# Graph encoder: edge-count adjacency, normalised layers, residual decoder, SAGE layers

A Trainium2 kernel in raw Bass, and a series of changes to it. Each change is traced through the code, then its result is given.

The kernel runs four blocks in turn, for the graph, the encoder, the decoder and the SAGE layers, over 1250 nodes held as ten tiles of 125 rows. The graph block counts edges into an adjacency held on chip, while the Scalar and Vector engines normalise pairs of input tiles and the Tensor engine accumulates in eight PSUM banks. Float32 matmul operands are split into high and low halves, and three of the four half products are summed. The decoder rotates two `y` and `z` buffers and three `xo` buffers through sync loads, Pool additions, Vector arithmetic and Scalar activations. Hand-written semaphore counts order every engine and transfer.

## The inputs

The reference program's inputs, by name, type and shape:

~~~text
x: float32 [1250, 1024]
src: int32 [20000]
dst: int32 [20000]
L0_gnn_ln_in_g: float32 [1024]
L0_gnn_ln_in_b: float32 [1024]
L0_gnn_W1: float32 [1024, 512]
L0_gnn_b1: float32 [512]
L0_gnn_W2: float32 [512, 256]
L0_gnn_b2: float32 [256]
L0_gnn_layer_Wa: float32 [3, 256, 256]
L0_gnn_layer_ba: float32 [3, 256]
L0_gnn_layer_Wb: float32 [3, 256, 256]
L0_gnn_layer_bb: float32 [3, 256]
L0_gnn_layer_ng: float32 [3, 256]
L0_gnn_layer_nb: float32 [3, 256]
L0_gnn_Wd1: float32 [256, 512]
L0_gnn_bd1: float32 [512]
L0_gnn_Wd2: float32 [512, 1024]
L0_gnn_bd2: float32 [1024]
L0_gnn_out_g: float32 [1024]
L0_gnn_out_b: float32 [1024]
L1_gnn_W_self0: float32 [1024, 1024]
L1_gnn_W_neigh0: float32 [1024, 1024]
L1_gnn_b0: float32 [1024]
L1_gnn_W_self1: float32 [1024, 1024]
L1_gnn_W_neigh1: float32 [1024, 1024]
L1_gnn_b1: float32 [1024]
~~~

## The kernel

This version passes the check below. Parts that the changes do not touch are left out, as marked.

~~~python
import concourse.bass as bass
from concourse import mybir
ALU = mybir.AluOpType
ACT = mybir.ActivationFunctionType
AX = mybir.AxisListType
F32 = mybir.dt.float32
F32R = mybir.dt.float32r
BF16 = mybir.dt.bfloat16
F16 = mybir.dt.float16
I32 = mybir.dt.int32
N, E = 1250, 20000
D, H, B, LAYERS = 1024, 512, 256, 3
NT = 125
T = N // NT
EC = 125
C = E // EC
PAIRS = T // 2
KD, KH, KB = D // 128, H // 128, B // 128
CH = 418
NCH = -(-N // CH)
NW = CH * NCH
EPS = 1e-5
HALVES = ((0, 0), (0, 1), (1, 0))
EXACT_COUNTS = 2 ** 12
EP = 80
DW = 50
WINDOWS = N // DW
KEYS = DW * T
GROUP = 2 * NT // DW
STATIC = 7
VISITS = STATIC + 1
VW = WINDOWS * VISITS
def raw(ap):
    return ap.bitcast(F32)
class Map:
    def __init__(self, nc, start):
        self.nc, self.at = nc, start
    def __call__(self, name, shape, dt):
# ... lines 39 to 43 left out
        return t
def newton_rstd(dve, done, count, rstd, var_eps, root, scratch):
    dve.reciprocal(rstd, root).then_inc(done, 1)
    dve.wait_ge(done, count + 1)
    dve.tensor_tensor(scratch, rstd, rstd, ALU.mult).then_inc(done, 1)
    dve.wait_ge(done, count + 2)
    dve.tensor_tensor(scratch, scratch, var_eps, ALU.mult).then_inc(done, 1)
    dve.wait_ge(done, count + 3)
    dve.tensor_scalar(scratch, scratch, -0.5, 1.5, ALU.mult, ALU.add).then_inc(done, 1)
    dve.wait_ge(done, count + 4)
    dve.tensor_tensor(rstd, rstd, scratch, ALU.mult).then_inc(done, 1)
    dve.wait_ge(done, count + 5)
def carry_waits(eng, carried):
    eng.sem_inc(carried, 1)
def norm_stats(dve, step, count, stats, mean_var, var_eps, var_ready, halves, carried):
    for h, half in enumerate(halves):
        dve.bn_stats(stats[:, h, :], half).then_inc(step, 1)
    dve.wait_ge(step, count + len(halves))
    carry_waits(dve, carried)
    dve.bn_aggr(mean_var, stats).then_inc(step, 1)
    dve.wait_ge(step, count + len(halves) + 1)
    dve.tensor_scalar(var_eps, mean_var[:, 1:2], EPS, None, ALU.add).then_inc(var_ready, 1)
def norm_shift(dve, shift, mean_var, rstd, norm_ready):
# ... lines 67 to 73 left out
def graph_block(nc, block, sem, io, s):
    RING, HT, NE = 12, T // 2, NT + 1
# ... lines 76 to 121 left out
    var_eps, root, rstd, shift, scratch = [at(n, [128, 2], F32) for n in ("var_eps", "root", "rstd", "shift", "scratch")]
    trips_i = at("trips_i", [128, PAIRS], I32)
    iota = at("iota", [128, KEYS], F16)
    assert at.at <= nc.sbuf_usable_end, at.at - nc.sbuf_usable_end
# ... lines 126 to 128 left out
    dst_f, src_f, part = at("dst_f", [128, 2, EC], F32), at("src_f", [128, 2, EC], F32), at("edge_part", [128, 2, EC], F32)
    table = at("range_table", [128, 4 + 2 * C], F32)
    edge_max = at("edge_max", [128, 2, 2], F32)
    diag = at("diag", [128, 2, 2, EP], F32)
    weighted = at("weighted", [128, 2, C], F32)
    reach = at("reach", [128, 2], F32)
    cols = at("range_cols", [128, 2], F32)
    row = at("range_row", [128, 3 * PAIRS + WINDOWS], F32)
    trips = at("trips", [128, PAIRS], F32)
    pick = at("pick", [128, 2, VW], F32)
    assert at.at <= s.wide_at + 8 * NW * KH
    ps_counts, ps_x, ps_z1 = s.banks[0:GROUP], s.banks[5:7], [s.banks[b] for b in (7, 5, 6, 7)]
    def node_cols(p, n=2):
        return slice(2 * p * NT, 2 * p * NT + n * NT)
    def rows_slot(p, u):
        return 1 if u else 2 * (p % 2)
    def tile_halves(p):
        return [(0, 2 * p), (1, 2 * p + 1)] if p % 2 == 0 else [(1, 2 * p), (0, 2 * p + 1)]
    def window_visits(p):
        return slice(p * GROUP, (p + 1) * GROUP)
    @block.sync
    def _(sp):
        sp.dma_start(dst_i[0:EP, :, :].rearrange("p j e -> p (j e)"), io["dst_chunks"]).then_inc(dst_in, 16)
        sp.dma_start(s.ident[:, :], io["ident"]).then_inc(table_in, 16)
        sp.dma_start(table[0:EP, :], io["range_table"]).then_inc(table_in, 16)
        sp.dma_start(src_i[0:EP, :, :].rearrange("p j e -> p (j e)"), io["src_chunks"]).then_inc(src_in, 16)
        sp.dma_start(visit_ids[0:1, :, :].rearrange("p g v -> p (g v)"), io["visit_ids"]).then_inc(visit_in, 16)
        sp.dma_start(iota[:, :], io["iota"]).then_inc(visit_in, 16)
        sp.dma_start(offsets[:, :, :, :].rearrange("p q g v -> p (q g v)"), io["key_offsets"].to_broadcast([128, 2 * VW]))\
          .then_inc(visit_in, 16)
        for to, name in ((s.ln_gb[:, :, :], "ln_gb"), (s.biases[:, :], "biases")):
            sp.dma_start(to, io[name]).then_inc(consts_in, 16)
        for n in range(KD // 2 + 1):
            unit = io["W1_pairs"][n, :, :] if n < KD // 2 else io["w_units"][0, :, :]
            sp.dma_start(w_f32[n][:, :], unit).then_inc(w_in[min(n // 2, 1)], 16)
        def load_rows(p):
            for u in range(2):
                sp.wait_ge(xhat_ready, 2 * p + u - 1)
                t = 2 * p + u
                sp.dma_start(x_rows[u][:, :], io["x"][t * NT:t * NT + 128, :]).then_inc(x_in[u], 16)
        load_rows(1)
        for p in range(PAIRS):
            if p + 2 < PAIRS:
                load_rows(p + 2)
            sp.wait_ge(counts_out, 2 * GROUP * (p + 1))
            if p >= 2:
                sp.wait_ge(eye_added, 2 * (p - 1))
            for t in (2 * p, 2 * p + 1):
                sp.dma_start(io["at_dram"][t, :, :, :], raw(s.at_[:, :, t * NT:(t + 1) * NT])).then_inc(at_stored[p % 2], 16)
        s.at_landed = [(at_stored[u], 32 * ((PAIRS + 1 - u) // 2)) for u in range(2)]
    @block.scalar
    def _(act):
        def take_root(p):
            act.wait_ge(var_ready, p + 1)
            act.activation(root[0:NT, :], var_eps[0:NT, :], ACT.Sqrt).then_inc(root_ready, 1)
        def normalize(p, u):
            t = 2 * p + u
            act.wait_ge(norm_ready, p + 1)
            act.wait_ge(x_in[u], 16 * (p + 1))
            if p > 0:
                act.wait_ge(xhat_read, t - 1)
            act.activation(xhat[u][0:NT, :], x_rows[u][0:NT, :], ACT.Identity, bias=shift[0:NT, u:u + 1],
                           scale=rstd[0:NT, u:u + 1]).then_inc(xhat_ready, 1)
        def affine(p, u):
            t = 2 * p + u
            act.wait_ge(xhat_read, t + 1)
            if t > 0:
                act.wait_ge(xt_split, t)
            for k in range(KD):
                act.activation(xt_f32[:, k, :], ps_x[k // 4][:, (k % 4) * NT:(k % 4 + 1) * NT], ACT.Identity,
                               bias=s.ln_gb[:, 1, k:k + 1], scale=s.ln_gb[:, 0, k:k + 1]).then_inc(xt_affine, 1)
            act.wait_ge(xt_affine, KD * (t + 1))
            if p + u > 1:
                act.wait_ge(z1_mm, KH * (p + u - 1))
            act.activation(xt[:, rows_slot(p, u), 0, :, 0:NT], xt_f32[:, :, :], ACT.Copy).then_inc(xt_hi, 1)
        def w1_high(n):
            hi = (w1[:, 0, 2 * n:2 * n + 2, :].rearrange("p k m -> p (k m)") if n < KD // 2 else s.wring[:, 0, 0, :])
            act.wait_ge(w_in[min(n // 2, 1)], 32 + 16 * min(n // 2, 1))
            act.activation(hi, w_f32[n][:, :], ACT.Copy).then_inc(w_hi, 1)
        def read_counts(p):
            with act.Fori(0, 2) as i:
                for j in range(GROUP):
                    g = GROUP * p + j
                    act.wait_ge(hot_free, GROUP * (STATIC * (p + 1) - 1) + j + 1)
                    act.activation(raw(s.at_[:, bass.ds(i * HT, HT), g * DW:(g + 1) * DW]),
                                   ps_counts[j][:, 0:KEYS].rearrange("p (d k) -> p k d", k=T)[:, bass.ds(i * HT, HT), :],
                                   ACT.Copy).then_inc(counts_out, 1)
        def relu(p, m):
            act.wait_ge(z1_mm, KH * p + m + 1)
            if m == 0 and p > 0:
                act.wait_ge(z1_split, p)
            act.activation(z1_f32[:, m, :], ps_z1[m][:, 0:2 * NE], ACT.Relu,
                           bias=s.biases[:, m:m + 1]).then_inc(z1_relu, 1)
        for u in range(2):
            act.dma_start(x_rows[u][:, :], io["x"][u * NT:u * NT + 128, :]).then_inc(x_in[u], 16)
        take_root(0)
        normalize(0, 0)
        normalize(0, 1)
        act.wait_ge(consts_in, 32)
        affine(0, 0)
        for n in range(KD // 2):
            w1_high(n)
        for p in range(PAIRS):
            affine(p, 1)
            if p == 0:
                take_root(1)
                normalize(1, 0)
            if p + 1 < PAIRS:
                normalize(p + 1, 1)
            if p == 0:
                w1_high(KD // 2)
            if p + 1 < PAIRS:
                affine(p + 1, 0)
            if p + 2 < PAIRS:
                take_root(p + 2)
            read_counts(p)
            relu(p, 0)
            relu(p, 1)
            if p + 2 < PAIRS:
                normalize(p + 2, 0)
            relu(p, 2)
            relu(p, 3)
            act.wait_ge(z1_relu, KH * (p + 1))
            if p == 0:
# ... lines 253 to 256 left out
            hi.then_inc(z1_hi, 1)
    @block.gpsimd
    def _(pool):
        def add_eye(p):
            pool.wait_ge(at_stored[p % 2], 32 * (p // 2 + 1))
            with pool.Fori(2 * p, 2 * p + 2) as t:
                block_t = raw(s.at_[0:NT, bass.ds(t, 1), bass.ds(t * NT, NT)]).rearrange("p a n -> p (a n)")
                pool.tensor_tensor(block_t, block_t, s.ident[0:NT, 0:NT], ALU.add).then_inc(eye_added, 1)
        pool.memset(hot_src[:, :, :], 1.0).then_inc(places_set, 1)
        pool.memset(more_src[:, :, :], 1.0).then_inc(places_set, 1)
        pool.memset(raw(xt[:, :, :, :, NT:NE]).rearrange("p s h k n -> p (s h k n)"), 0.0).then_inc(places_set, 1)
        pool.wait_ge(src_in, 16)
        pool.tensor_copy(src_f[0:EP, :, :], src_i[0:EP, :, :]).then_inc(edge_step, 1)
        pool.wait_ge(edge_step, 1)
        pool.tensor_scalar(part[0:EP, :, :], src_f[0:EP, :, :], 1.0 / NT, 0.5 / NT - 0.5, ALU.mult, ALU.add)\
            .then_inc(edge_step, 1)
        pool.wait_ge(edge_step, 2)
        pool.tensor_scalar(part[0:EP, :, :], part[0:EP, :, :], float(3 * 2 ** 22), None, ALU.add).then_inc(edge_step, 1)
        pool.wait_ge(edge_step, 3)
        pool.tensor_scalar(part[0:EP, :, :], part[0:EP, :, :], float(-3 * 2 ** 22), None, ALU.add).then_inc(edge_step, 1)
        pool.wait_ge(edge_step, 4)
        pool.wait_ge(dst_cast, 1)
        pool.tensor_scalar(keys[0][0:EP, :, :], dst_f[0:EP, :, :], float(T), None, ALU.mult).then_inc(edge_step, 1)
        pool.wait_ge(edge_step, 5)
        pool.tensor_tensor(keys[0][0:EP, :, :], keys[0][0:EP, :, :], part[0:EP, :, :], ALU.add).then_inc(keys_ready, 1)
        pool.tensor_scalar(part[0:EP, :, :], part[0:EP, :, :], float(-NT), None, ALU.mult).then_inc(edge_step, 1)
        pool.wait_ge(edge_step, 6)
        pool.tensor_tensor(keys[1][0:EP, :, :], src_f[0:EP, :, :], part[0:EP, :, :], ALU.add).then_inc(keys_ready, 1)
        pool.wait_ge(trips_ready, 1)
        pool.tensor_scalar(trips[0:1, 0:1], row[0:1, 0:1], 1.0, None, ALU.add).then_inc(trips_known, 1)
        for p in range(1, PAIRS):
            pool.wait_ge(trips_known, p)
            pool.tensor_tensor(trips[0:1, p:p + 1], trips[0:1, p - 1:p], row[0:1, p:p + 1], ALU.add).then_inc(trips_known, 1)
        pool.wait_ge(trips_known, PAIRS)
        pool.tensor_copy(trips_i[0:1, :], trips[0:1, :]).then_inc(trips_known, 1)
        pool.memset(raw(s.at_[:, :, N:NW]), 0.0).then_inc(padded, 1)
        for p in range(PAIRS):
            add_eye(p)
        pool.wait_ge(z1_split, 1)
        for hl in range(2):
            pool.memset(raw(s.wide[:, hl, :, N:NW]), 0.0).then_inc(padded, 1)
        pool.wait_ge(padded, 3)
    @block.vector
    def _(dve):
        def statistics(p):
            for u in range(2):
                dve.wait_ge(x_in[u], 16 * (p + 1))
                for h in range(2):
                    dve.bn_stats(stats[0:NT, u, h, :], x_rows[u][0:NT, 512 * h:512 * h + 512]).then_inc(stat_step, 1)
            dve.wait_ge(stat_step, 6 * p + 4)
            for u in range(2):
                dve.bn_aggr(mean_var[0:NT, u, :], stats[0:NT, u, :, :]).then_inc(stat_step, 1)
            dve.wait_ge(stat_step, 6 * p + 6)
            dve.tensor_scalar(var_eps[0:NT, :], mean_var[0:NT, :, 1], EPS, None, ALU.add).then_inc(var_ready, 1)
        def normalizer(p):
            dve.wait_ge(var_ready, p + 1)
            dve.wait_ge(root_ready, p + 1)
            newton_rstd(dve, norm_step, 5 * p, rstd[0:NT, :], var_eps[0:NT, :], root[0:NT, :], scratch[0:NT, :])
# ... lines 315 to 323 left out
        def more(p, first_trip, last_trip):
            own = window_visits(p)
            with dve.Fori(first_trip, last_trip) as trip:
                dve.tensor_scalar(visits[0:EP, own], visits[0:EP, own], 1.0, None, ALU.add).then_inc(more_visit, 1)
                dve.wait_ge(more_visit, trip)
                dve.tensor_scalar(more_pick[0:EP, 0, :], visits[0:EP, own], chunk_ids[0:EP, 0:1], None, ALU.is_equal)
                dve.tensor_scalar(more_pick[0:EP, 1, :], visits[0:EP, own], chunk_ids[0:EP, 1:2], None, ALU.is_equal)\
                   .then_inc(more_picked, 1)
                dve.wait_ge(more_free, trip)
# ... lines 333 to 342 left out
                dve.tensor_tensor(tab[0:EC, :, own, STATIC],
                                  ps_z1[0][0:EC, 0:2 * GROUP].rearrange("p (q g) -> p q g", q=2),
                                  offsets[0:EC, :, own, STATIC], ALU.subtract).then_inc(more_tab, 1)
        def norm_low(p, u):
            t = 2 * p + u
# ... lines 348 to 364 left out
        dve.wait_ge(dst_cast, 1)
        dve.tensor_reduce(edge_max[0:EP, 0, :], dst_f[0:EP, :, :], AX.X, ALU.max).then_inc(rng_step, 1)
        dve.tensor_reduce(edge_max[0:EP, 1, :], dst_f[0:EP, :, :], AX.X, ALU.min).then_inc(rng_step, 1)
        dve.wait_ge(table_in, 32)
        dve.wait_ge(rng_step, 2)
        for q in range(2):
            for j in range(2):
                dve.tensor_scalar(diag[0:EP, q, j, :], s.ident[0:EP, 0:EP], edge_max[0:EP, q, j:j + 1], None, ALU.mult)\
                   .then_inc(rng_diag, 1)
        dve.wait_ge(rng_spread, 1)
        dve.scalar_tensor_tensor(out=weighted[0:WINDOWS, 0, :], in0=ps_counts[0][0:WINDOWS, C:2 * C],
                                 scalar=table[0:WINDOWS, 3:4], in1=table[0:WINDOWS, 4:4 + C], op0=ALU.is_lt, op1=ALU.mult)\
           .then_inc(rng_step, 1)
        dve.scalar_tensor_tensor(out=weighted[0:WINDOWS, 1, :], in0=ps_counts[0][0:WINDOWS, 0:C],
                                 scalar=table[0:WINDOWS, 2:3], in1=table[0:WINDOWS, 4 + C:4 + 2 * C], op0=ALU.is_ge,
                                 op1=ALU.mult).then_inc(rng_step, 1)
        dve.wait_ge(rng_step, 4)
        dve.tensor_reduce(reach[0:WINDOWS, :], weighted[0:WINDOWS, :, :], AX.X, ALU.max).then_inc(rng_step, 1)
        dve.wait_ge(rng_step, 5)
# ... lines 384 to 392 left out
        rows = ps_counts[1]
        need, limit, most = [row[0:1, j * PAIRS:(j + 1) * PAIRS] for j in range(3)]
        start = row[0:1, 3 * PAIRS:3 * PAIRS + WINDOWS]
        dve.tensor_reduce(most, rows[0:1, WINDOWS:2 * WINDOWS].rearrange("p (q j) -> p q j", j=GROUP), AX.X, ALU.max)\
           .then_inc(row_step, 1)
# ... lines 398 to 400 left out
        dve.tensor_scalar(limit, need, -1.0, float(C - STATIC), ALU.mult, ALU.add).then_inc(row_step, 1)
        dve.wait_ge(row_step, 2)
        dve.tensor_tensor(start.rearrange("p (q j) -> p q j", j=GROUP),
                          rows[0:1, 0:WINDOWS].rearrange("p (q j) -> p q j", j=GROUP),
                          limit.unsqueeze(2).broadcast_to([1, PAIRS, GROUP]), ALU.min).then_inc(row_step, 1)
        dve.wait_ge(row_step, 3)
        dve.wait_ge(visit_in, 48)
        dve.tensor_tensor(visit_ids[0:1, :, :], visit_ids[0:1, :, :],
                          start.unsqueeze(2).broadcast_to([1, WINDOWS, VISITS]), ALU.add).then_inc(visit_row, 1)
        dve.wait_ge(visit_spread, 1)
        spread = ps_counts[2][0:EP, 0:VW]
        for j in range(2):
            dve.tensor_scalar(pick[0:EP, j, :], spread, table[0:EP, j:j + 1], None, ALU.is_equal).then_inc(picked, 1)
        dve.tensor_copy(visits[0:EP, :], spread.rearrange("p (g v) -> p g v", v=VISITS)[:, :, STATIC]).then_inc(row_step, 1)
        dve.tensor_copy(chunk_ids[0:EP, :], table[0:EP, 0:2]).then_inc(row_step, 1)
        statistics(0)
        normalizer(0)
        dve.wait_ge(picks, 1)
        dve.tensor_tensor(tab[0:EC, :, :, :].rearrange("p q g v -> p (q g v)"), ps_counts[3][0:EC, 0:2 * VW],
# ... lines 420 to 423 left out
        n, first_trip = 0, 1
        for p in range(PAIRS):
            for j in range(GROUP):
                for v in range(STATIC - 1):
# ... lines 428 to 442 left out
            if p == 0:
                dve.wait_ge(trips_known, PAIRS + 1)
            last_trip = dve.value_load(trips_i[0:1, p:p + 1], min_val=p + 2, max_val=(C - STATIC) * (p + 1) + 1)
            more(p, first_trip, last_trip)
# ... lines 447 to 462 left out
    def _(pe):
# ... lines 464 to 516 left out
        pe.matmul(ps_counts[0][0:WINDOWS, 0:2 * C], ones[0:EP, 0:WINDOWS], diag[0:EP, :, :, :].rearrange("p q j e -> p (q j e)"),
                  start=True, stop=True).then_inc(rng_spread, 1)
        pe.wait_ge(table_in, 32)
        pe.wait_ge(rng_cols, 2)
        for q in range(2):
# ... lines 522 to 532 left out
        for p in range(PAIRS):
# ... lines 534 to 543 left out
            if p == 0:
                pe.wait_ge(trips_known, PAIRS + 1)
            last_trip = pe.value_load(trips_i[0:1, p:p + 1], min_val=p + 2, max_val=(C - STATIC) * (p + 1) + 1)
            more(p, first_trip, last_trip)
# ... lines 548 to 554 left out
def encoder_block(nc, block, sem, io, s):
# ... lines 556 to 590 left out
    UNITS = UNIT_B1 + LAYERS - 1
    SLOT = [0, 1, 0, 1, 0]
    FREED = [0, 0, 1, 2, 3]
    ZC = KB * NCH
    TILES = [0] + [min(T, (c + 1) * CH // NT) for c in range(NCH)]
    GROUPS = list(zip(TILES, TILES[1:]))
    ROOTS = len(GROUPS)
    assert GROUPS == [(0, 3), (3, 6), (6, 10)]
    Z0 = ZC
    ZD = Z0 + ZC * LAYERS
    def chunk(j):
        return j % KB, slice((j // KB) * CH, (j // KB + 1) * CH)
    def over_layers(eng, layer):
        with eng.Fori(0, LAYERS - 1) as i:
            layer(i, False)
        layer(LAYERS - 1, True)
    def nodes(t):
        return slice(t * NT, (t + 1) * NT)
# ... lines 609 to 613 left out
    def _(sp):
        for landed, count in s.at_landed:
            sp.wait_ge(landed, count)
        sp.dma_start(deg_parts[0:T, :, :], io["at_dram"][:, NT, :, :]).then_inc(deg_in, 16)
        for i in range(LAYERS):
            sp.dma_start(bb_row[:, i, :], io["bb"][i:i + 1, :].to_broadcast([128, B])).then_inc(vec_in, 16)
        for n in range(1, UNITS):
            if n >= 2:
                sp.wait_ge(w_ready, n)
            sp.dma_start(w_f32[:, :], io["w_units"][n, :, :]).then_inc(w_in, 16)
            if n == UNIT_WD1:
                for k in range(2):
                    sp.dma_start(wd_f32[k][:, :], io["Wd2"][k * 128:(k + 1) * 128, :]).then_inc(wd_in[k], 16)
        sp.wait_ge(w_ready, UNITS)
        sp.dma_start(w_f32[:, :], io["Wd2"][2 * 128:3 * 128, :]).then_inc(wd_in[2], 16)
        sp.wait_ge(wd_ready, 1)
        sp.dma_start(wd_f32[0][:, :], io["Wd2"][3 * 128:4 * 128, :]).then_inc(wd_in[0], 16)
        sp.wait_ge(z_mm, ZD)
        for row, name in ((s.bd_row, "bd2"), (s.bias_row, "out_b"), (s.gain_row, "out_g")):
            sp.dma_start(row[:, :], io[name].to_broadcast([128, D])).then_inc(s.row_in, 16)
        for u in range(2):
            sp.dma_start(s.xo[u][:, :], io["x"][u * NT:u * NT + 128, :]).then_inc(s.dx_in[u], 16)
    @block.gpsimd
    def _(pool):
        def halves(n, slot):
            pool.wait_ge(w_in, 16 * (n + 1))
            carry_waits(pool, s.carried)
            pool.tensor_copy(s.wring[:, slot, 0, :], w_f32[:, :]).then_inc(w_hi, 1)
            pool.wait_ge(w_hi, n + 1)
            pool.tensor_tensor(s.wring[:, slot, 1, :], w_f32[:, :], raw(s.wring[:, slot, 0, :]), ALU.subtract)\
                .then_inc(w_ready, 1)
        def layer(i, last):
            def add(t):
                pool.wait_ge(t_out, KB * (T * i + t + 1))
                pool.tensor_tensor(h_f32[:, :, nodes(t)], h_f32[:, :, nodes(t)], z_new[t % 2][:, :, :], ALU.add)\
                    .then_inc(h_added, 1)
            for lo in (0, 3):
                add(lo)
                add(lo + 1)
                h_low(pool, i, lo)
                add(lo + 2)
                h_low(pool, i, lo + 1)
                h_low(pool, i, lo + 2)
            for t in range(6, T):
                add(t)
            if not last:
                pool.wait_ge(w_free, FREED[UNIT_B1] + i)
                halves(UNIT_B1 + i, SLOT[UNIT_B1])
        pool.sem_inc(w_in, 16)
        pool.sem_inc(w_hi, 1)
        pool.sem_inc(w_ready, 1)
        pool.sem_inc(h_added, 2)
        for n in range(1, UNIT_B1):
            if FREED[n]:
                pool.wait_ge(w_free, FREED[n])
            halves(n, SLOT[n])
        over_layers(pool, layer)
        for k in range(KH):
            hi, lo = [s.w_self[:, h, k * D:(k + 1) * D] for h in range(2)]
            pool.wait_ge(wd_hi, k + 1)
            pool.tensor_tensor(lo, wd_f32[k % 3][:, :], raw(hi), ALU.subtract).then_inc(wd_ready, 1)
    @block.scalar
    def _(act):
        def relu(n, j, bias):
            act.wait_ge(z_mm, n + 1)
            act.wait_ge(z_split, n + 1)
            carry_waits(act, s.carried)
            act.activation(act_out[j % 2][:, :], ps_z[j % 2][:, 0:CH], ACT.Relu,
                           bias=s.biases[:, bass.ds(bias, 1)]).then_inc(z_out, 1)
# ... lines 683 to 757 left out
    def _(dve):
# ... lines 759 to 767 left out
        def add_bias(i, t):
# ... lines 769 to 772 left out
            dve.wait_ge(b_added, T * i + t + 1)
            dve.bn_stats(b_st[0:NT, t, :], zb[0:NT, t, :]).then_inc(b_stats, 1)
        def variances(i, group):
            lo, hi = GROUPS[group]
# ... lines 777 to 782 left out
        def normalize(i, group):
            lo, hi = GROUPS[group]
            dve.wait_ge(b_var, ROOTS * i + group + 1)
            dve.wait_ge(b_root, ROOTS * i + group + 1)
            newton_rstd(dve, b_step, (T + 5 * ROOTS) * i + hi + 5 * group, b_rs[0:NT, lo:hi], b_ve[0:NT, lo:hi],
                        b_rt[0:NT, lo:hi], b_scr[0:NT, lo:hi])
            for t in range(lo, hi):
                dve.tensor_scalar(zb[0:NT, t, :], zb[0:NT, t, :], b_mv[0:NT, t, 0:1], b_rs[0:NT, t:t + 1],
                                  ALU.subtract, ALU.mult).then_inc(b_norm, 1)
# ... lines 792 to 856 left out
    def _(pe):
# ... lines 858 to 954 left out
        pe.wait_ge(deg_summed, 1)
        pe.transpose(ps_t[1][0:NT, 0:T], degrees[0:T, :], s.ident[0:T, 0:T]).then_inc(deg_turned, 1)
        pe.wait_ge(w_ready, UNIT_WA + 1)
        for t in range(T):
            if t == 4:
                pe.wait_ge(degree_part, 1)
                pe.transpose(ps_t[0][0:1, 0:NT], degree_max[0:NT, :], s.ident[0:NT, 0:NT]).then_inc(degree_row, 1)
            pe.wait_ge(z_split, 2 + KB * (((t + 1) * NT - 1) // CH + 1))
            if t >= 4:
                pe.wait_ge(g_lo, t - 3)
            g_tile(t, weights(SLOT[UNIT_WA], 0))
        pe.wait_ge(g_mm, T)
        pe.sem_inc(w_free, 1)
        pe.wait_ge(degree_known, 1)
        max_degree = pe.value_load(s.max_degree[0:1, 0:1], min_val=0, max_val=E)
        over_layers(pe, layer)
def decoder_block(nc, block, sem, io, s):
    x_in, row_in = s.dx_in, s.row_in
    y_mm, y_added, xb_ready, xo_ready, z1_ready, z2_ready = (sem("y_mm"), sem("y_added"), sem("xb_ready"),
        sem("xo_ready"), sem("z1_ready"), sem("z2_ready"))
    mean_ready, sq_ready, root_ready, rstd_step, rstd_ready = [[sem(f"dec_{n}{j}") for j in range(2)]
        for n in ("mean_ready", "sq_ready", "root_ready", "rstd_step", "rstd_ready")]
    const_set, shift_ready, x2_ready = sem("const_set"), sem("shift_ready"), sem("x2_ready")
    x2_turned, ht_filled = sem("x2_turned"), sem("ht_filled")
    x2_out = [sem("x2_out0"), sem("x2_out1")]
    wn_in, wn_hi, wn_ready = [sem("wn_in0"), sem("wn_in1")], sem("wn_hi"), sem("wn_ready")
    at = Map(nc, s.dec_at)
    w_f32 = [at(f"wn_f32_{u}", [128, 512], F32) for u in range(2)]
    squares = at("squares", [128, D], BF16)
# ... lines 984 to 991 left out
    at = Map(nc, s.row_at + 5 * 4 * D)
    xo = s.xo + [at("dec_x2", [128, D], F32)]
    y, z = [[at(f"{n}{u}", [128, D], F32) for u in range(2)] for n in ("dec_y", "dec_z")]
    assert at.at <= s.ht_at, at.at - s.ht_at
    gain_row, bias_row, bd_row = s.gain_row, s.bias_row, s.bd_row
    x2, banks, ht = s.rows, s.banks, s.ht
    @block.sync
    def _(sp):
        def store(t):
            sp.wait_ge(x2_ready, t + 3)
            sp.dma_start(io["x2_dram"][t, :, :], x2[t % 2][:, :]).then_inc(x2_out[t % 2], 16)
        sp.dma_start(xo[2][:, :], io["x"][2 * NT:2 * NT + 128, :]).then_inc(x_in[2], 16)
        for t in range(3, T):
            sp.wait_ge(z2_ready, t - 2)
            sp.dma_start(xo[t % 3][:, :], io["x"][t * NT:t * NT + 128, :]).then_inc(x_in[t % 3], 16)
            store(t - 3)
        for layer in range(2):
            sp.dma_start(s.sage_bias[:, layer, :], io["sage_b"][layer:layer + 1, :].to_broadcast([128, D]))\
              .then_inc(s.bias_in, 16)
        for t in range(T - 3, T):
            store(t)
        s.x2_landed = [(x2_out[u], 16 * (T // 2 + 1)) for u in range(2)]
    @block.gpsimd
    def _(pool):
        pool.memset(eps[:, :], EPS).then_inc(const_set, 1)
        for u in range(2):
            pool.memset(x2[u][:, :], 0.0).then_inc(const_set, 1)
        for u in range(2):
            pool.dma_start(w_f32[u][:, :], io["w_neigh"][0, 0, u]).then_inc(wn_in[u], 16)
        pool.wait_ge(row_in, 48)
        for t in range(T):
            u = t % 2
            pool.wait_ge(x_in[t % 3], 16 * (t // 3) + 16)
            if t >= 2:
                pool.wait_ge(z1_ready, t - 1)
                pool.wait_ge(sq_ready[0], t - 1)
            pool.tensor_tensor(y[u][0:NT, :], xo[t % 3][0:NT, :], bd_row[0:NT, :], ALU.add).then_inc(xb_ready, 1)
            pool.wait_ge(xb_ready, t + 1)
            pool.tensor_tensor(xo[t % 3][0:NT, :], xo[t % 3][0:NT, :], bias_row[0:NT, :], ALU.add).then_inc(xo_ready, 1)
            if t < KD:
                pool.wait_ge(wn_in[u], 16 * (t // 2) + 16)
                hi, lo = [s.w_neigh[:, h, t * 512:(t + 1) * 512] for h in range(2)]
                pool.tensor_copy(hi, w_f32[u][:, :]).then_inc(wn_hi, 1)
                pool.wait_ge(wn_hi, t + 1)
                pool.tensor_tensor(lo, w_f32[u][:, :], raw(hi), ALU.subtract).then_inc(wn_ready, 1)
                if t + 2 < KD:
                    pool.wait_ge(wn_ready, t + 1)
                    pool.dma_start(w_f32[u][:, :], io["w_neigh"][0, 0, t + 2]).then_inc(wn_in[u], 16)
    @block.scalar
    def _(act):
        def deviations(t, j):
            u = t % 2
            act.wait_ge(mean_ready[j], t + 1)
            act.activation(squares[0:NT, :], (z if j else y)[u][0:NT, :], ACT.Square,
                           bias=minus_mean[j][u][0:NT, :], accum_out=square_sum[j][u][0:NT, :]).then_inc(sq_ready[j], 1)
            act.wait_ge(sq_ready[j], t + 1)
            act.activation(root[j][u][0:NT, :], square_sum[j][u][0:NT, :], ACT.Sqrt, bias=eps[0:NT, :],
                           scale=1.0 / D).then_inc(root_ready[j], 1)
        def normalize(t):
            u = t % 2
            act.wait_ge(shift_ready, t + 1)
            act.wait_ge(x2_out[u], 16 * (t // 2) + 16)
            act.wait_ge(x2_turned, t + 1)
            act.activation(x2[u][0:NT, :], z[u][0:NT, :], ACT.Identity, bias=shift[u][0:NT, :],
                           scale=rstd[1][u][0:NT, :]).then_inc(x2_ready, 1)
        def fill(t):
            act.wait_ge(x2_turned, t + 3)
            for b in range(2):
                act.activation(ht[:, 4 * b:4 * b + 4, t * NT:(t + 1) * NT],
                               banks[4 + 2 * (t % 2) + b][:, 0:4 * NT].rearrange("p (k n) -> p k n", k=4), ACT.Copy)\
                   .then_inc(ht_filled, 1)
        for u in range(2):
            act.sem_inc(x2_out[u], 16)
        act.sem_inc(x2_turned, 2)
        act.wait_ge(const_set, 3)
        for t in range(T):
            deviations(t, 0)
            if t >= 1:
                normalize(t - 1)
            deviations(t, 1)
            if t >= 1:
                fill(t - 1)
        normalize(T - 1)
        fill(T - 1)
    @block.vector
    def _(dve):
        def rstds(t, j):
            u = t % 2
            ve, rs, sc = var_eps[j][u][0:NT, :], rstd[j][u][0:NT, :], scratch[j][u][0:NT, :]
            dve.wait_ge(sq_ready[j], t + 1)
            dve.tensor_scalar(ve, square_sum[j][u][0:NT, :], 1.0 / D, EPS, ALU.mult, ALU.add).then_inc(rstd_step[j], 1)
            dve.wait_ge(root_ready[j], t + 1)
            dve.reciprocal(rs, root[j][u][0:NT, :]).then_inc(rstd_step[j], 1)
            dve.wait_ge(rstd_step[j], 4 * t + 2)
            dve.scalar_tensor_tensor(out=sc, in0=rs, scalar=ve, in1=rs, op0=ALU.mult, op1=ALU.mult)\
               .then_inc(rstd_step[j], 1)
            dve.wait_ge(rstd_step[j], 4 * t + 3)
            dve.tensor_scalar(sc, sc, -0.5, 1.5, ALU.mult, ALU.add).then_inc(rstd_step[j], 1)
            dve.wait_ge(rstd_step[j], 4 * t + 4)
            dve.tensor_tensor(rs, rs, sc, ALU.mult).then_inc(rstd_ready[j], 1)
            dve.wait_ge(rstd_ready[j], t + 1)
        def second_rstd(t):
            u = t % 2
            dve.wait_ge(x2_ready, t + 1)
            rstds(t, 1)
            dve.tensor_tensor(shift[u][0:NT, :], minus_mean[1][u][0:NT, :], rstd[1][u][0:NT, :], ALU.mult)\
               .then_inc(shift_ready, 1)
        def tile(t):
            u = t % 2
            dve.wait_ge(y_mm, t + 1)
            dve.wait_ge(xb_ready, t + 1)
            for c in range(2):
                cols = slice(512 * c, 512 * c + 512)
                dve.scalar_tensor_tensor(out=y[u][0:NT, cols], in0=banks[2 * u + c][0:NT, :], scalar=1.0,
                                         in1=y[u][0:NT, cols], op0=ALU.mult, op1=ALU.add,
                                         accum_out=y_sum[u][0:NT, c:c + 1]).then_inc(y_added, 1)
            dve.wait_ge(y_added, 2 * t + 2)
            dve.tensor_scalar(minus_mean[0][u][0:NT, :], y_sum[u][0:NT, 0:1], y_sum[u][0:NT, 1:2], -1.0 / D,
                              ALU.add, ALU.mult).then_inc(mean_ready[0], 1)
            if t >= 1:
                second_rstd(t - 1)
            dve.wait_ge(mean_ready[0], t + 1)
            dve.wait_ge(x2_ready, t + 1)
            dve.scalar_tensor_tensor(out=z[u][0:NT, :], in0=y[u][0:NT, :], scalar=minus_mean[0][u][0:NT, :],
                                     in1=gain_row[0:NT, :], op0=ALU.add, op1=ALU.mult).then_inc(z1_ready, 1)
            rstds(t, 0)
            dve.wait_ge(z1_ready, t + 1)
            dve.wait_ge(xo_ready, t + 1)
            dve.scalar_tensor_tensor(out=z[u][0:NT, :], in0=z[u][0:NT, :], scalar=rstd[0][u][0:NT, :],
                                     in1=xo[t % 3][0:NT, :], op0=ALU.mult, op1=ALU.add,
                                     accum_out=z_sum[u][0:NT, :]).then_inc(z2_ready, 1)
            dve.wait_ge(z2_ready, t + 1)
            dve.tensor_scalar(minus_mean[1][u][0:NT, :], z_sum[u][0:NT, :], -1.0 / D, None, ALU.mult)\
               .then_inc(mean_ready[1], 1)
        dve.sem_inc(x2_ready, 2)
        dve.wait_ge(row_in, 48)
        for t in range(T):
            tile(t)
        second_rstd(T - 1)
    @block.tensor
    def _(pe):
        def product(t):
            if t >= 2:
                pe.wait_ge(y_added, 2 * (t - 1))
            for c in range(2):
                for k in range(KH):
                    for p, (a, b) in enumerate(HALVES):
                        mm = pe.matmul(banks[2 * (t % 2) + c][0:NT, :], s.wide[:, a, k, t * NT:(t + 1) * NT],
                                       s.w_self[:, b, k * D + 512 * c:k * D + 512 * c + 512],
                                       start=(k == 0 and p == 0), stop=(k == KH - 1 and p == 2))
            mm.then_inc(y_mm, 1)
        def turn(t):
            pe.wait_ge(x2_ready, t + 3)
            if t >= 2:
                pe.wait_ge(ht_filled, 2 * (t - 1))
            for k in range(KD):
                mm = pe.transpose(banks[4 + 2 * (t % 2) + k // 4][:, (k % 4) * NT:(k % 4 + 1) * NT],
                                  x2[t % 2][0:NT, k * 128:(k + 1) * 128], s.ident[0:NT, 0:NT])
            mm.then_inc(x2_turned, 1)
        for t in range(T):
            product(t)
            if t >= 2:
                turn(t - 2)
        for t in range(T - 2, T):
            turn(t)
# ... lines 1157 to 1161 left out
def sage_block(nc, block, sem, io, s):
# ... lines 1163 to 1188 left out
    HF = T // 2
    OUT_ROWS = ((0, 120), (120, NT))
    PHASES = [(l, hf, agg) for l in range(2) for hf in range(2) for agg in range(2)]
# ... lines 1192 to 1235 left out
    def _(pool):
        for u in range(2):
            pool.memset(o[u][:, :], 0.0).then_inc(o_set, 1)
        for phase, (l, hf, agg) in enumerate(PHASES):
            if phase == 0:
                continue
            w = io["w_self" if agg else "w_neigh"]
            to = s.w_self if agg else s.w_neigh
            for u in range(2):
                pool.dma_start(w_f32[u][:, :], w[l, hf, u]).then_inc(w_in[u], 16)
            if phase >= 2:
                pool.wait_ge(h_used, T * (phase - 1) + 2)
            for k in range(KD):
                u = k % 2
                c = KD * (phase - 1) + k
                hi, lo = [to[:, h, k * 512:(k + 1) * 512] for h in range(2)]
                pool.wait_ge(w_in[u], 16 * (c // 2 + 1))
                pool.tensor_copy(hi, w_f32[u][:, :]).then_inc(w_hi, 1)
                pool.wait_ge(w_hi, c + 1)
                pool.tensor_tensor(lo, w_f32[u][:, :], raw(hi), ALU.subtract).then_inc(w_ready, 1)
                pool.wait_ge(w_ready, c + 1)
                if k + 2 < KD:
                    pool.dma_start(w_f32[u][:, :], w[l, hf, k + 2]).then_inc(w_in[u], 16)
    def through(eng, phase, stage, tile):
        if phase == 0:
            for u in range(2):
# ... lines 1262 to 1271 left out
    def _(act):
        def stage(phase, i, u):
            n0, g0, o0 = counted(phase)
            t = 2 * i + u
# ... lines 1276 to 1326 left out
    def _(dve):
        def stage(phase, i, u):
            n0, g0, o0 = counted(phase)
            t = 2 * i + u
            dve.wait_ge(st_hi, n0 + t + 1)
            dve.tensor_tensor(st[u][:, 1, :, :], ht[:, :, bass.ds(t * NT, NT)], raw(st[u][:, 0, :, :]),
                              ALU.subtract).then_inc(st_ready, 1)
# ... lines 1334 to 1422 left out
def places(nc):
# ... lines 1424 to 1454 left out
    s.dx_in = [nc.alloc_semaphore(f"dx_in{u}") for u in range(3)]
    s.row_in = nc.alloc_semaphore("row_in")
    s.rows_in = [nc.alloc_semaphore(f"rows_in{u}") for u in range(2)]
    s.bias_in = nc.alloc_semaphore("bias_in")
    s.turned = nc.alloc_semaphore("turned")
    s.carried = nc.alloc_semaphore("carried")
    s.banks = [nc.alloc_psum_tensor(f"bank{b}", [128, 512], F32) for b in range(8)]
    return s
def layout(inputs):
# ... lines 1464 to 1478 left out
    out = {
        "x": np.concatenate([a["x"], np.zeros((128 - NT, D), np.float32)]),
        "src_chunks": a["src"].reshape(EP, 2 * EC),
        "dst_chunks": a["dst"].reshape(EP, 2 * EC),
        "range_table": table,
        "visit_ids": np.tile(np.arange(VISITS), WINDOWS).astype(np.float32)[None],
        "key_offsets": np.concatenate([np.repeat(KEYS * np.arange(WINDOWS), VISITS), np.zeros(VW)]).astype(np.float32)[None],
        "iota": np.broadcast_to(np.arange(KEYS).astype(np.float16), (128, KEYS)),
        "ident": np.eye(128, dtype=np.float32),
        "biases": np.concatenate([cols(g["b1"]), cols(g["b2"])] + [cols(g[n]) for n in
                                 ("layer_ba", "layer_ng", "layer_nb")] + [cols(g["bd1"])], 1),
# ... lines 1490 to 1496 left out
        "Wd2": g["Wd2"],
        "bd2": g["bd2"][None], "out_g": g["out_g"][None], "out_b": g["out_b"][None],
        "w_self": np.stack([a["L1_gnn_W_self0"], a["L1_gnn_W_self1"]]).reshape(2, KD, 128, 2, 512).transpose(0, 3, 1, 2, 4),
        "w_neigh": np.stack([a["L1_gnn_W_neigh0"], a["L1_gnn_W_neigh1"]]).reshape(2, KD, 128, 2, 512).transpose(0, 3, 1, 2, 4),
        "sage_b": np.stack([a["L1_gnn_b0"], a["L1_gnn_b1"]]),
        "ln_gb": np.stack([cols(g["ln_in_g"]), cols(g["ln_in_b"])], 1),
    }
    return {name: np.ascontiguousarray(v) for name, v in out.items()}
def program(nc, io):
    s = places(nc)
    for stage in (graph_block, encoder_block, decoder_block, sage_block):
        with nc.Block() as block:
            stage(nc, block, nc.alloc_semaphore, io, s)
def kernel(**inputs):
    import concourse.bacc as bacc
    import numpy as np
    from concourse.bass_utils import run_bass_kernel_spmd
    nc = bacc.Bacc("TRN2", target_bir_lowering=False, num_devices=1)
    arrays = layout(inputs)
    io = {name: nc.dram_tensor(name, a.shape, mybir.dt.from_np(a.dtype), kind="ExternalInput").ap()
          for name, a in arrays.items()}
    for name, shape in (("at_dram", (T, 128, T, NT)), ("x2_dram", (T, 128, D)), ("h1_dram", (T, 128, D)),
                        ("y_dram", (T, 128, 512))):
        io[name] = nc.dram_tensor(name, shape, F32, kind="Internal").ap()
    io["out"] = nc.dram_tensor("out", (N, D), F32, kind="ExternalOutput").ap()
    program(nc, io)
    r = run_bass_kernel_spmd(nc, [arrays], core_ids=[0])
    return np.asarray(r.results[0]["out"])
~~~

## The check

Each version is built for the chip and then run in the instruction-level simulator with its race detector on. The run must end, and the outputs must be finite and agree with the reference within bounds. A version can fail by a data race (a PSUM bank conflict among them), a semaphore race, a deadlock, NaN or inf, wrong values, a read of memory that it has not written, or a refusal by the build. The simulator fills memory that was never written with NaN and refuses most reads of bytes that still belong to an earlier tile.

## Change 1, to the kernel above

~~~diff
--- before.py
+++ after.py
@@ -149,8 +149,6 @@
     @block.sync
     def _(sp):
         sp.dma_start(dst_i[0:EP, :, :].rearrange("p j e -> p (j e)"), io["dst_chunks"]).then_inc(dst_in, 16)
-        sp.dma_start(s.ident[:, :], io["ident"]).then_inc(table_in, 16)
-        sp.dma_start(table[0:EP, :], io["range_table"]).then_inc(table_in, 16)
         sp.dma_start(src_i[0:EP, :, :].rearrange("p j e -> p (j e)"), io["src_chunks"]).then_inc(src_in, 16)
         sp.dma_start(visit_ids[0:1, :, :].rearrange("p g v -> p (g v)"), io["visit_ids"]).then_inc(visit_in, 16)
         sp.dma_start(iota[:, :], io["iota"]).then_inc(visit_in, 16)
@@ -219,14 +217,18 @@
                 act.wait_ge(z1_split, p)
             act.activation(z1_f32[:, m, :], ps_z1[m][:, 0:2 * NE], ACT.Relu,
                            bias=s.biases[:, m:m + 1]).then_inc(z1_relu, 1)
+        act.dma_start(s.ident[:, :], io["ident"]).then_inc(table_in, 16)
+        act.dma_start(table[0:EP, :], io["range_table"]).then_inc(table_in, 16)
         for u in range(2):
             act.dma_start(x_rows[u][:, :], io["x"][u * NT:u * NT + 128, :]).then_inc(x_in[u], 16)
+        w1_high(0)
+        w1_high(1)
         take_root(0)
         normalize(0, 0)
         normalize(0, 1)
         act.wait_ge(consts_in, 32)
         affine(0, 0)
-        for n in range(KD // 2):
+        for n in range(2, KD // 2):
             w1_high(n)
         for p in range(PAIRS):
             affine(p, 1)
~~~

The loads of `s.ident` and `table` move from the sync queue to the scalar queue, and `w1_high(0)` and `w1_high(1)` move ahead of `take_root(0)`. Two things are to be checked: whether the `w_in[0]` loads complete without anything the scalar engine issues after these two calls, and whether every first reader of `s.ident` and `table` is ordered after both loads by `table_in`.

`w1_high(0)` and `w1_high(1)` each wait for `w_in[0]` at 32 + 16 * 0 = 32. Sync feeds it from `for n in range(KD // 2 + 1)`: of the five loads, n = 0 and n = 1 go to `w_in[0]`, 16 each. Sync has no wait ahead of that loop; its first is in `load_rows(1)`, after it. Before the two calls the Scalar engine issues only transfers, including both `x_rows` loads that `statistics(0)` needs. So the 32 arrives from sync alone, and `take_root(0)` is then reached. `w_hi` still counts n = 0, 1, 2, 3 and then 4.

`table_in` reaches 32 only when both 16-count loads have landed, whichever queue issues them. The Vector engine waits for 32 before the `diag` products read `s.ident`, and its `table` reads follow; the Tensor engine has its own `pe.wait_ge(table_in, 32)`. Pool reads `s.ident` in `add_eye`, behind `at_stored`. Those stores wait for `counts_out`, which the Scalar engine raises after `take_root(0)`, hence after `var_ready` and the Vector engine's `table_in` wait. Every reader printed here is covered.

Verdict: it passes the check.

Result: the version passed the check.

## Change 2, to the kernel above

This one passes the check and is taken as given; some later changes start from it.

~~~diff
--- before.py
+++ after.py
@@ -175,6 +175,7 @@
                 sp.wait_ge(eye_added, 2 * (p - 1))
             for t in (2 * p, 2 * p + 1):
                 sp.dma_start(io["at_dram"][t, :, :, :], raw(s.at_[:, :, t * NT:(t + 1) * NT])).then_inc(at_stored[p % 2], 16)
+        s.at_stored = at_stored
         s.at_landed = [(at_stored[u], 32 * ((PAIRS + 1 - u) // 2)) for u in range(2)]
     @block.scalar
     def _(act):
@@ -970,8 +971,8 @@
         over_layers(pe, layer)
 def decoder_block(nc, block, sem, io, s):
     x_in, row_in = s.dx_in, s.row_in
-    y_mm, y_added, xb_ready, xo_ready, z1_ready, z2_ready = (sem("y_mm"), sem("y_added"), sem("xb_ready"),
-        sem("xo_ready"), sem("z1_ready"), sem("z2_ready"))
+    y_mm, y_added, z1_ready, z2_ready = sem("y_mm"), sem("y_added"), sem("z1_ready"), sem("z2_ready")
+    y_in, xb_ready, xo_ready = [[sem(f"{n}{u}") for u in range(2)] for n in ("dec_y_in", "xb_ready", "xo_ready")]
     mean_ready, sq_ready, root_ready, rstd_step, rstd_ready = [[sem(f"dec_{n}{j}") for j in range(2)]
         for n in ("mean_ready", "sq_ready", "root_ready", "rstd_step", "rstd_ready")]
     const_set, shift_ready, x2_ready = sem("const_set"), sem("shift_ready"), sem("x2_ready")
@@ -1000,8 +1001,18 @@
         def store(t):
             sp.wait_ge(x2_ready, t + 3)
             sp.dma_start(io["x2_dram"][t, :, :], x2[t % 2][:, :]).then_inc(x2_out[t % 2], 16)
+        def start_y(t):
+            sp.dma_start(y[t % 2][:, :], io["x"][t * NT:t * NT + 128, :]).then_inc(y_in[t % 2], 16)
+        for t in range(2):
+            start_y(t)
         sp.dma_start(xo[2][:, :], io["x"][2 * NT:2 * NT + 128, :]).then_inc(x_in[2], 16)
+        sp.wait_ge(z1_ready, 1)
+        sp.wait_ge(sq_ready[0], 1)
+        start_y(2)
         for t in range(3, T):
+            sp.wait_ge(z1_ready, t - 1)
+            sp.wait_ge(sq_ready[0], t - 1)
+            start_y(t)
             sp.wait_ge(z2_ready, t - 2)
             sp.dma_start(xo[t % 3][:, :], io["x"][t * NT:t * NT + 128, :]).then_inc(x_in[t % 3], 16)
             store(t - 3)
@@ -1022,12 +1033,12 @@
         for t in range(T):
             u = t % 2
             pool.wait_ge(x_in[t % 3], 16 * (t // 3) + 16)
+            pool.wait_ge(y_in[u], 16 * (t // 2) + 16)
+            pool.dma_start(y[u][0:NT, :], io["bd2"].to_broadcast([NT, D]), accum_op=ALU.add).then_inc(xb_ready[u], 16)
             if t >= 2:
-                pool.wait_ge(z1_ready, t - 1)
-                pool.wait_ge(sq_ready[0], t - 1)
-            pool.tensor_tensor(y[u][0:NT, :], xo[t % 3][0:NT, :], bd_row[0:NT, :], ALU.add).then_inc(xb_ready, 1)
-            pool.wait_ge(xb_ready, t + 1)
-            pool.tensor_tensor(xo[t % 3][0:NT, :], xo[t % 3][0:NT, :], bias_row[0:NT, :], ALU.add).then_inc(xo_ready, 1)
+                pool.wait_ge(z2_ready, t - 1)
+            pool.dma_start(xo[t % 3][0:NT, :], io["out_b"].to_broadcast([NT, D]), accum_op=ALU.add)\
+                .then_inc(xo_ready[u], 16)
             if t < KD:
                 pool.wait_ge(wn_in[u], 16 * (t // 2) + 16)
                 hi, lo = [s.w_neigh[:, h, t * 512:(t + 1) * 512] for h in range(2)]
@@ -1099,7 +1110,7 @@
         def tile(t):
             u = t % 2
             dve.wait_ge(y_mm, t + 1)
-            dve.wait_ge(xb_ready, t + 1)
+            dve.wait_ge(xb_ready[u], 16 * (t // 2) + 16)
             for c in range(2):
                 cols = slice(512 * c, 512 * c + 512)
                 dve.scalar_tensor_tensor(out=y[u][0:NT, cols], in0=banks[2 * u + c][0:NT, :], scalar=1.0,
@@ -1116,7 +1127,7 @@
                                      in1=gain_row[0:NT, :], op0=ALU.add, op1=ALU.mult).then_inc(z1_ready, 1)
             rstds(t, 0)
             dve.wait_ge(z1_ready, t + 1)
-            dve.wait_ge(xo_ready, t + 1)
+            dve.wait_ge(xo_ready[u], 16 * (t // 2) + 16)
             dve.scalar_tensor_tensor(out=z[u][0:NT, :], in0=z[u][0:NT, :], scalar=rstd[0][u][0:NT, :],
                                      in1=xo[t % 3][0:NT, :], op0=ALU.mult, op1=ALU.add,
                                      accum_out=z_sum[u][0:NT, :]).then_inc(z2_ready, 1)
@@ -1504,7 +1515,20 @@
     return {name: np.ascontiguousarray(v) for name, v in out.items()}
 def program(nc, io):
     s = places(nc)
-    for stage in (graph_block, encoder_block, decoder_block, sage_block):
+    own = []
+    def graph_sem(name):
+        own.append(nc.alloc_semaphore(name))
+        return own[-1]
+    with nc.Block() as block:
+        graph_block(nc, block, graph_sem, io, s)
+    done = [x for x in own if x not in s.at_stored]
+    nc.clear_and_free_semaphores(done)
+    kept = [nc.alloc_semaphore(f"kept{n}") for n in range(len(done))]
+    with nc.Block() as block:
+        encoder_block(nc, block, nc.alloc_semaphore, io, s)
+    for x in kept:
+        nc.release_semaphore(x)
+    for stage in (decoder_block, sage_block):
         with nc.Block() as block:
             stage(nc, block, nc.alloc_semaphore, io, s)
 def kernel(**inputs):
~~~

## Change 3, on top of change 2

~~~diff
--- before.py
+++ after.py
@@ -1029,14 +1029,11 @@
             pool.memset(x2[u][:, :], 0.0).then_inc(const_set, 1)
         for u in range(2):
             pool.dma_start(w_f32[u][:, :], io["w_neigh"][0, 0, u]).then_inc(wn_in[u], 16)
-        pool.wait_ge(row_in, 48)
         for t in range(T):
             u = t % 2
             pool.wait_ge(x_in[t % 3], 16 * (t // 3) + 16)
             pool.wait_ge(y_in[u], 16 * (t // 2) + 16)
             pool.dma_start(y[u][0:NT, :], io["bd2"].to_broadcast([NT, D]), accum_op=ALU.add).then_inc(xb_ready[u], 16)
-            if t >= 2:
-                pool.wait_ge(z2_ready, t - 1)
             pool.dma_start(xo[t % 3][0:NT, :], io["out_b"].to_broadcast([NT, D]), accum_op=ALU.add)\
                 .then_inc(xo_ready[u], 16)
             if t < KD:
~~~

The Pool engine's `row_in` wait and its `z2_ready` wait before the accumulating DMA into `xo` are removed. Two things are to be checked: whether Pool reads nothing in the decoder that `row_in` guards, and whether the accumulate counted on `xo_ready[u]` for one tile has completed before the accumulate two tiles later can increment that semaphore.

`row_in` counts the loads of `bd_row`, `bias_row` and `gain_row`. In the version it starts from, Pool's accumulates take `io["bd2"]` and `io["out_b"]` from DRAM, and the Vector engine guards `gain_row` with its own `dve.wait_ge(row_in, 48)`. Losing Pool's `row_in` wait harms nothing.

Tiles 0 and 2 both count on `xo_ready[0]`, 16 each. At tile 2 Pool waits for `x_in[2]`, loaded without any wait in the decoder, and for `y_in[0]` at 32. Sync issues that second `y[0]` load after `z1_ready` 1 and `sq_ready[0]` 1. In `tile(0)` the Vector engine raises `z1_ready` before `rstds(t, 0)`, and only later reaches `dve.wait_ge(xo_ready[u], 16 * (t // 2) + 16)`. The `wn_` waits concern Pool's own weights.

So tile 2's accumulate may run while tile 0's is in flight and before that wait. The Trainium skill's "DMA: Bandwidth & Descriptors" has 16 engines each add one, and two transfers sharing a semaphore can fill each other's count. The wait for 16 can pass with `xo[0]` incomplete, on a chip too.

Verdict: it fails with a semaphore race.

Result: the version failed with a semaphore race.

~~~text
SemaphoreRace: Pool (I-5496) increments semaphore 209:xo_ready0 from 16 to 32 and is not ordered after DVE (I-5739)'s wait for it >= 16, which can be met by Pool (I-5476) (incremented it to 16) and also by this update: on hardware the wait may pass after either.
~~~

## Change 4, to the kernel above

~~~diff
--- before.py
+++ after.py
@@ -1018,7 +1018,6 @@
             pool.memset(x2[u][:, :], 0.0).then_inc(const_set, 1)
         for u in range(2):
             pool.dma_start(w_f32[u][:, :], io["w_neigh"][0, 0, u]).then_inc(wn_in[u], 16)
-        pool.wait_ge(row_in, 48)
         for t in range(T):
             u = t % 2
             pool.wait_ge(x_in[t % 3], 16 * (t // 3) + 16)
~~~

The Pool engine's wait for `row_in` to reach 48, ahead of the decoder's tile loop, is removed. Two things are to be checked: whether the loads of `bd_row` and `bias_row` are ordered before Pool's `tensor_tensor` reads by some remaining wait, and whether the vector engine's reads of `gain_row` stay behind a `row_in` wait of their own.

After `sp.wait_ge(z_mm, ZD)` sync issues, with no wait between them, the loads of `s.bd_row`, `s.bias_row`, `s.gain_row`, `s.xo[0]` and `s.xo[1]`. Each spans 128 rows on both sides, so each is split over all 16 DMA engines. Pool's tile 0 begins with `pool.wait_ge(x_in[t % 3], 16 * (t // 3) + 16)`: 16 on `x_in[0]`, one increment per engine of the `s.xo[0]` load.

The Trainium skill's "DMA: Bandwidth & Descriptors" makes each increment a strongly ordered write, landing only after every earlier write from that engine. The row loads' shares lie ahead in the same 16 rings, so the full 16 means `bd_row` and `bias_row` have landed. Issue order alone would not show this; the count from all 16 engines does. Both `tensor_tensor` reads follow it, and later tiles follow in Pool's program.

`gain_row` is read by the Vector engine as `in1=gain_row[0:NT, :]`. Its `dve.wait_ge(row_in, 48)` still precedes `for t in range(T)`, and three loads of 16 make exactly 48. Pool's removed line added nothing to that count.

Verdict: it passes the check.

Result: the version passed the check.

## Change 5, on top of change 2

~~~diff
--- before.py
+++ after.py
@@ -1029,7 +1029,6 @@
             pool.memset(x2[u][:, :], 0.0).then_inc(const_set, 1)
         for u in range(2):
             pool.dma_start(w_f32[u][:, :], io["w_neigh"][0, 0, u]).then_inc(wn_in[u], 16)
-        pool.wait_ge(row_in, 48)
         for t in range(T):
             u = t % 2
             pool.wait_ge(x_in[t % 3], 16 * (t // 3) + 16)
~~~

The Pool engine's wait for `row_in` to reach 48, ahead of the decoder's tile loop, is removed. Two things are to be checked: whether nothing Pool reads or writes in its loop depends on the `bd_row`, `bias_row` and `gain_row` loads, and whether the accumulating DMAs into `y` and `xo` are still ordered by `y_in`, `x_in` and `z2_ready` alone.

In the version it starts from, Pool's loop accumulates from `io["bd2"]` and `io["out_b"]` in DRAM into `y` and `xo`, and splits `w_f32` into `s.w_neigh`. It touches none of `bd_row`, `bias_row` or `gain_row`. The Vector engine reads `gain_row` behind its own `dve.wait_ge(row_in, 48)`. Pool's first wait, `x_in[0]` at 16, is met by a load that sync issues after `sp.wait_ge(z_mm, ZD)`, so the loop still starts behind the encoder products that `z_mm` counts up to `ZD`.

For `y`, sync reloads tile t only at `z1_ready` and `sq_ready[0]` of t - 1, which cover tile t - 2's last Vector and Scalar reads. Pool then needs `y_in[u]` at 16 * (t // 2) + 16, and the Vector engine needs the same on `xb_ready[u]`.

For `xo`, from t = 3 tile t's load waits for `z2_ready` t - 2, tile t - 3's read of that buffer, and Pool waits for each tile's `x_in`. From t = 2 the accumulate also waits for `z2_ready` t - 1. The Vector engine raises that after its `xo_ready[u]` wait for tile t - 2, so two accumulates never compete for one count.

Verdict: it passes the check.

Result: the version passed the check.
